# A change to a kernel

A Trainium2 kernel in raw Bass. Each change is traced through the code before it is run; then its result is given, and at the end why.

## The inputs

The reference program's inputs, by name, type and shape:

~~~text
x: float32 [32, 512, 256]
adj: float32 [32, 512, 512]
L0_gnn_W: float32 [256, 256]
L0_gnn_b: float32 [256]
L0_gnn_bn_weight: float32 [256]
L0_gnn_bn_bias: float32 [256]
L0_gnn_res_weight: float32 []
L1_gnn_Wq: float32 [256, 256]
L1_gnn_Wk: float32 [256, 256]
L1_gnn_Wv: float32 [256, 256]
L1_gnn_Wo: float32 [256, 256]
L1_gnn_bo: float32 [256]
L2_gnn_epsilon: float32 []
L2_gnn_W1: float32 [256, 1024]
L2_gnn_b1: float32 [1024]
L2_gnn_rms_weight: float32 [1024]
L2_gnn_W2: float32 [1024, 256]
L2_gnn_b2: float32 [256]
L3_gnn_W: float32 [256, 256]
L3_gnn_a: float32 [4, 128]
~~~

## The kernel

This version passes the check below. Parts that the changes do not touch are left out, as marked.

~~~python
import concourse.bass as bass
from concourse import mybir
from contextlib import ExitStack
import numpy as np
P = 128
G, N, D = 32, 512, 256
T = N // P
K = D // P
H1, DH1 = 8, 32
HID = 1024
KH = HID // P
H3, DH3 = 4, 64
LN_EPS, BN_EPS, RMS_EPS = 1e-5, 1e-5, 1e-6
SLOPE = 0.2
ROW_SHIFT = 3 * DH1
ROW_LOW = 32
# ... lines 17 to 19 left out
RING = 4
LEAD = 2
E_SHIFT, Z_MAX, Y_MIN = 40.0, 95.0, -126.0
class Signal:
    def __init__(self, sem, per, unit=1):
        self.sem, self.per, self.unit = sem, per * unit, unit
    def upto(self, g, k):
        return self.sem, g.loop * (g.step * self.per) + (g.off * self.per + k * self.unit)
class Graph:
    def __init__(self, loop, off=0, step=1):
        self.loop, self.off, self.step = loop, off, step
# ... lines 31 to 36 left out
    def index(self):
        return self.loop * self.step + self.off
    def below(self, n):
        return isinstance(self.loop, int) and self.index() < n
def first(g):
    return g.below(1)
# ... lines 43 to 65 left out
def gnn_stack(nc, x, adjT, w0T, b0, bn_w, bn_b, res_w, wqT, wkT, wvT, woT, bo, eps, w1, b1, rms_w, w2, b2,
              w3, att, adj, out):
    f32, bf16, f32r = mybir.dt.float32, mybir.dt.bfloat16, mybir.dt.float32r
    ALU, ACT, AX = mybir.AluOpType, mybir.ActivationFunctionType, mybir.AxisListType
    ctx = ExitStack()
    with ctx:
        def sb(name, *shape, dt=f32):
            return ctx.enter_context(nc.sbuf_tensor(name, list(shape), dt))
        def signal(name, per=1, unit=1):
            return Signal(ctx.enter_context(nc.semaphore(name)), per, unit)
# ... lines 76 to 79 left out
        ident = sb("ident", P, P)
        ones = sb("ones", P, P)
        minus_half = sb("minus_half", P, T)
        sel3 = sb("sel3", ROW_LOW + H3, H3, P, dt=f32r)
        u_parts = sb("u_parts", ROW_LOW + H3, N, dt=f32r)
        e_shift = sb("e_shift", P, 2)
        w0_s, wo_s, w3_s = (sb(n, P, K, D) for n in ("w0_s", "wo_s", "w3_s"))
        wq_s, wk_s, wv_s = (sb(n, P, 2, K, D, dt=f32r) for n in ("wq_s", "wk_s", "wv_s"))
        self_at = w0_s[:, :, :].rearrange("p k (b n) -> p (k b) n", n=P)
        w1_s = sb("w1_s", P, 2, K, HID, dt=f32r)
        w2_s = sb("w2_s", P, KH, D)
        bo_s, b2_s = (sb(n, P, D) for n in ("bo_s", "b2_s"))
        b1_s = sb("b1_s", P, KH)
        rms_s = sb("rms_s", P, KH)
        resw_s = sb("resw_s", P, 1)
        eps_s = sb("eps_s", P, 1)
        eps_ident = sb("eps_ident", P, P)
        half_rms = sb("half_rms", P, KH)
        att_w = sb("att_w", P, K, ROW_LOW + H3)
# ... lines 99 to 103 left out
        bnw_s, bnb_s = bn_c[:, 5, :], bn_c[:, 6, :]
# ... lines 105 to 107 left out
        a_o = sb("a_o", P, T, D)
        a_at = sb("a_at", P, 2, N)
# ... lines 110 to 114 left out
        k_parts = sb("k_parts", P, H1, N, dt=f32r)
        v1 = sb("v1", P, T * H1 // 2, 3, DH1)
# ... lines 117 to 120 left out
        att1T = sb("att1T", P, K, N)
        rden1 = sb("rden1", P, N)
        b0_s = rden1[:, 0:D]
# ... lines 124 to 127 left out
        hsq = sb("hsq", P, RING, N)
        p3T = sb("p3T", P, T, N)
        ms = sb("ms", P, T)
        rrms = sb("rrms", P, T)
        diag = sb("diag", P, T, P)
        x3 = sb("x3", P, T, D)
        v3 = sb("v3", P, T * H3, DH3 + 1)
# ... lines 135 to 147 left out
        att_s = x_mid[:, 0:2, :].rearrange("p a b -> p (a b)").rearrange("p (h d) -> p h d", h=H3)
        att_t = x_mid[:, 2, :].rearrange("p (h d) -> p h d", h=H3)
        def two(t, a, b):
            return t[:, a:b, :].rearrange("p (c a) (b d) -> p c (a b) d", c=2, d=D)
        c_at = pT
        c_x, c_xres = two(hid, 0, 4), two(hid, 4, 8)
        c_o, c_sq = two(hsq, 0, 4), two(p3T, 0, 4)
        c_h, c_hT = a_h, b_at[:, K:2 * K, :]
        c_hs = [[a_xbo[:, 2 * q:2 * q + 2, :] for q in range(2)],
                [diag[:, :, :].rearrange("p (b c) n -> p b (c n)", b=2), row_buf[:, :].rearrange("p (b d) -> p b d", b=2)]]
# ... lines 158 to 172 stand in the diff
        c_eye = signal("c_eye")
        c_deg_sum = signal("c_deg_sum")
        c_deg_in = signal("c_deg_in", 2)
# ... lines 176 to 202 left out
        w_high = signal("w_high", 5)
        w_low = signal("w_low", 5)
# ... lines 205 to 257 left out
        def first_pass(eng, parts):
            def step(s, par):
                for ahead, part in parts:
                    g = Graph(s.loop, s.off + ahead, s.step)
                    if not isinstance(s.loop, int) or 0 <= g.index() < G:
                        part(g, (par + ahead) % 2)
            for n in range(-4, 2):
                step(Graph(n), n % 2)
            with eng.Fori(1, G // 2 - 2) as i:
                for o in range(2):
                    step(Graph(i, o, 2), o)
            for n in range(G - 4, G + 1):
                step(Graph(n), n % 2)
        block = ctx.enter_context(nc.Block())
        @block.sync
# ... lines 273 to 293 stand in the diff
                sp.dma_start(c_x[:, par], nodes(x, g)).then_inc(c_x_in[par].sem, 16)
            def load_at(g, par):
                if not g.below(2):
                    sp.wait_ge(*c_agg.upto(g.plus(-1), 0))
                sp.dma_start(c_at[:, par], nodes(adjT, g)).then_inc(c_at_in[par].sem, 16)
            def store_res(g, par):
                sp.wait_ge(*c_xres_ok.upto(g, 1))
                sp.dma_start(nodes(x_res, g), c_xres[:, par]).then_inc(c_xres_out[par].sem, 16)
            def store_o(g, par):
                sp.wait_ge(*c_o_ok.upto(g, 1))
                sp.dma_start(nodes(pre_bn, g), c_o[:, par]).then_inc(c_o_out[par].sem, 16)
# ... lines 305 to 315 stand in the diff
            def load_a(g):
                if not first(g):
                    sp.wait_ge(*lns["a"]["h"].upto(g, 0))
                    sp.wait_ge(*a_xbo_ok.upto(g, 0))
                sp.dma_start(a_o[:, :, :], nodes(pre_bn, g)).then_inc(a_x_in.sem, 16)
                if not first(g):
                    sp.wait_ge(*a_filled[0].upto(g.plus(-1), 1))
                sp.dma_start(a_xr[:, :, :], nodes(x_res, g)).then_inc(a_x_in.sem, 16)
            def load_at(q):
                def f(g):
                    if q or not first(g):
                        sp.wait_ge(*a_mask_ok.upto(g, q))
                    sp.dma_start(a_at[:, :, :], nodes(adjT, g)[:, 2 * q:2 * q + 2, :]).then_inc(a_at_in.sem, 16)
                return f
# ... lines 330 to 339 left out
            def sort_parts(u, dst, srcs):
                def f(g):
                    r = DH1
                    p, n = a_unit(u)
                    sp.wait_ge(*a_copied[p].upto(g, n + 1))
                    for c, src in enumerate(srcs):
                        for i in range(P // r):
                            sp.dma_start(dst[c * r:(c + 1) * r, i::P // r, :].bitcast(f32),
                                         src[i * r:(i + 1) * r]).then_inc(a_qk_in.sem, 16)
                return f
            def put_shift(g):
                sp.wait_ge(*o_copied.upto(g, 1))
                for h in range(H1):
                    sp.dma_start(q_parts[ROW_SHIFT:ROW_SHIFT + 1, h, :].bitcast(f32),
                                 shiftT[h:h + 1, :].bitcast(f32)).then_inc(a_shift_in.sem, 16)
            second_pass(sp, {
                "a.load": load_a, **{f"a.load{q}": load_at(q) for q in range(2)}, "b.load": load_b,
                "p.sortq": sort_parts(U_Q, q_parts, (q_high.bitcast(f32), q_high.bitcast(f32), q_low)),
                "p.sortk": sort_parts(U_K, k_parts, (k_high.bitcast(f32), k_low, k_high.bitcast(f32))),
                "a.putshift": put_shift, "h.store": store})
            sp.wait_ge(b_stored.sem, G * 16)
        @block.gpsimd
        def _(pool):
# ... lines 363 to 389 stand in the diff
                pool.wait_ge(*lns[s]["ve"].upto(g, 1))
                power(ln[s]["rs"][:, :, 0], ln[s]["ve"][:, :, 0], T).then_inc(lns[s]["rs"].sem, 1)
            def add_o(g, par):
                pool.wait_ge(*c_o_ok.upto(g, 1))
                if not first(g):
                    pool.wait_ge(*c_added[1 - par].upto(g.half(), 2 * par))
                nc.gpsimd.tensor_tensor(sum_o[:, :, :], sum_o[:, :, :], c_o[:, par], ALU.add).then_inc(c_added[par].sem, 1)
            def add_sq(g, par):
                pool.wait_ge(*c_sq_ok.upto(g, 1))
                nc.gpsimd.tensor_tensor(sum_sq[:, :, :], sum_sq[:, :, :], c_sq[:, par], ALU.add).then_inc(c_added[par].sem, 1)
            def degree_power(g, par):
                pool.wait_ge(*c_deg_ok.upto(g, 1))
                power(c_deg[:, 3, :], c_deg[:, 1, :], T).then_inc(c_pow.sem, 1)
                pool.wait_ge(*c_deg_in.upto(g, 2))
                pool.wait_ge(*c_pow.upto(g, 1))
# ... lines 405 to 411 stand in the diff
                pool.wait_ge(*a_x1_step.upto(g, 3))
                if not first(g):
                    pool.wait_ge(*o_copied.upto(g, 0))
                nc.gpsimd.tensor_tensor(a_xbo[:, :, :], a_o[:, :, :], bo_s[:, None, :].broadcast_to([P, T, D]),
                                        ALU.add).then_inc(a_xbo_ok.sem, 1)
            def b_bias(g):
                pool.wait_ge(*lns["b"]["h"].upto(g, 1))
                nc.gpsimd.tensor_tensor(x_mid[:, :, :], x_mid[:, :, :], b2_s[:, None, :].broadcast_to([P, T, D]),
                                        ALU.add).then_inc(b_xb2_ok.sem, 1)
# ... lines 421 to 424 left out
            def a_mask(h):
                def f(g):
                    pool.wait_ge(*a_copied[0].upto(g, U_ST // 2 + h + 1))
                    if h < 1:
                        pool.wait_ge(*a_mask_ok.upto(g, 1))
                    half = pT[:, h % 2, 0:2]
                    nc.gpsimd.tensor_tensor(half, half, node_edge[:, 0:2, :], ALU.mult).then_inc(a_masked[0].sem, 1)
                return f
            def b_sumsq(t):
                def f(g):
                    for done in ((0, 1) if t == 1 else (t,)):
                        p, n = b_unit(V_HID + done)
                        pool.wait_ge(*b_copied[p].upto(g, n + 1))
                    if t > 1:
                        pool.wait_ge(*b_summed.upto(g, t - 1))
                    nc.gpsimd.tensor_tensor(hsum[:, :], hsum[:, :] if t > 1 else hsq[:, 0, :], hsq[:, t % RING, :],
                                            ALU.add).then_inc(b_summed.sem, 1)
                return f
            second_pass(pool, {
                "p.rstd": lambda g: rstd("a", g), "b.rstd": lambda g: rstd("b", g), "b.rstd3": lambda g: rstd("d", g),
                "a.bias": a_bias, "b.bias": b_bias, "b.rrms": b_ms,
                **{f"a.mask{h}": a_mask(h) for h in range(H1)}, **{f"b.sumsq{t}": b_sumsq(t) for t in range(1, KH)}})
        @block.scalar
        def _(act):
            def normalise(s, g, dst, src):
                act.wait_ge(*lns[s]["sh"].upto(g, 1))
                for t in range(T):
# ... lines 452 to 468 stand in the diff
                for t in range(T):
                    src = (obank if t < 2 else bank[2])[:, (t % 2) * D:(t % 2 + 1) * D]
                    i = nc.scalar.activation(c_o[:, par, t, :], src, ACT.Copy, scale=c_dis[:, par, t:t + 1])
                i.then_inc(c_o_ok.sem, 1)
            def square(g, par):
                act.wait_ge(*c_o_ok.upto(g, 1))
                nc.scalar.activation(c_sq[:, par], c_o[:, par], ACT.Square).then_inc(c_sq_ok.sem, 1)
            def copy_hT(g, par):
                act.wait_ge(*c_hT_sum.upto(g, 1))
                nc.scalar.activation(c_hT[:, :, :], pair[0][:, :, :], ACT.Copy).then_inc(c_hT_ok.sem, 1)
            def scale_lin(g, par):
                act.wait_ge(*c_dis_ok.upto(g, 1))
                for q in range(2):
                    act.wait_ge(*c_biased.upto(g, q + 1))
# ... lines 483 to 489 stand in the diff
                nc.scalar.activation(dst, pair[p][:, :, :], func, **more).then_inc(a_copied[p].sem, 1)
            def a_high(i, u, high):
                def f(g):
                    p, n = a_unit(u)
                    act.wait_ge(*a_filled[p].upto(g, n + 1))
                    if not first(g):
                        act.wait_ge(*a_qk_in.upto(g, 0))
                    nc.scalar.activation(high, pair[p][:, :, :], ACT.Copy).then_inc(a_high_ok.sem, 1)
                return f
            def a_v(g):
# ... lines 500 to 503 left out
                nc.scalar.activation(v1[:, :, 0::2, :], pair[p][:, :, :].rearrange("p a (h c d) -> p (a h) c d", c=2, d=DH1),
                                     ACT.Copy).then_inc(a_copied[p].sem, 1)
            def a_turn(g):
                p, n = a_unit(U_HT)
                act.wait_ge(*a_filled[p].upto(g, n + 1))
                if not g.below(LEAD):
                    act.wait_ge(*b_filled[b_unit(V_HID + KH - 1)[0]].upto(g.plus(-LEAD), b_unit(V_HID + KH - 1)[1] + 1))
                nc.scalar.activation(hT[:, 0], pair[p][:, :, :], ACT.Copy).then_inc(a_turned.sem, 1)
            def a_shift(g):
                act.wait_ge(*shift_sum.upto(g, 1))
                nc.scalar.activation(shiftT[:, :], obank[0:H1, :], ACT.Copy).then_inc(o_copied.sem, 1)
            def a_exp(h, q):
                def f(g):
                    if h >= 2:
                        act.wait_ge(*a_used.upto(g, 2 * (h // 2 - 1) + q + 1))
                    a_take(g, U_ST + 2 * h + q, pT[:, h % 2, 2 * q:2 * q + 2, :], ACT.Exp, scale=DH1 ** -0.5)
# ... lines 520 to 534 left out
            def b_take(g, u, dst, func=ACT.Copy, src=None, **more):
                p, n = b_unit(u)
                act.wait_ge(*b_filled[p].upto(g, n + 1))
                nc.scalar.activation(dst, bank[p][:, :] if src is None else src, func, **more).then_inc(b_copied[p].sem, 1)
            def b_hid(t):
                def f(g):
                    p, n = b_unit(V_HID + t)
                    act.wait_ge(*b_filled[p].upto(g, n + 1))
                    if t >= RING:
                        act.wait_ge(*b_summed.upto(g, max(1, t - RING)))
                    nc.scalar.activation(hid[:, t, :], bank[p][:, :], ACT.Identity, bias=b1_s[:, t:t + 1])
                    nc.scalar.activation(hsq[:, t % RING, :], bank[p][:, :], ACT.Square,
                                         bias=b1_s[:, t:t + 1]).then_inc(b_copied[p].sem, 1)
                return f
            def b_tanhs(n):
                def f(g):
                    for t in (2 * n, 2 * n + 1):
                        act.wait_ge(*b_norm.upto(g, t + 1))
                        if t >= RING:
                            act.wait_ge(*b_gated.upto(g, t - RING + 1))
                        nc.scalar.activation(hsq[:, t % RING, :], hid[:, t, :], ACT.Tanh,
                                             scale=half_rms[:, t:t + 1]).then_inc(b_tanh.sem, 1)
                return f
            def b_agg(j):
                def f(g):
                    p, n = b_unit(V_AGG + j)
                    act.wait_ge(*b_filled[p].upto(g, n + 1))
                    if j == 0 and (not isinstance(g.loop, int) or g.below(G - LEAD + 1)):
                        p_, n_ = a_unit(U_V)
                        act.wait_ge(*a_filled[p_].upto(g.plus(LEAD - 1), n_ + 1))
                    nc.scalar.activation(hT[:, 0, j, :], bank[p][:, :], ACT.Copy).then_inc(b_agg_high.sem, 1)
# ... lines 566 to 576 left out
            def b_exps(g):
                act.wait_ge(*b_keys.upto(g, 1))
                keys = slice(ROW_LOW, ROW_LOW + H3)
                nc.scalar.activation(vT[0], yk, ACT.Exp, bias=e_shift[keys, 0:1]).then_inc(b_key_exps.sem, 1)
# ... lines 581 to 585 left out
                nc.scalar.activation(u_parts[0:H3], zq, ACT.Exp, bias=e_shift[0:H3, 1:2], scale=1.0 - SLOPE).then_inc(b_query.sem, 1)
                act.wait_ge(*b_query.upto(g, 1))
                nc.scalar.activation(zq, zq, ACT.Exp, bias=e_shift[0:H3, 1:2],
                                     scale=1.0 - SLOPE).then_inc(b_query.sem, 1)
            second_pass(act, {
                "p.norm": lambda g: normalise("a", g, a_h, a_o), "b.norm": b_normalise,
# ... lines 592 to 595 left out
                **{f"b.aggc{j}": b_agg(j) for j in range(K)},
                **{f"b.hidc{t}": b_hid(t) for t in range(KH)}, **{f"b.tanh{n}": b_tanhs(n) for n in range(4)},
                **{f"b.flip3c{j}": b_copy(V_HT, d_hT, j) for j in range(K)},
# ... lines 599 to 627 stand in the diff
                i.then_inc(lns[s]["st"].sem, 1)
                dve.wait_ge(*lns[s]["st"].upto(g, 1))
                st, mv, q4 = ln[s]["st"], ln[s]["mv"], ln[s]["rs"]
                nc.vector.tensor_tensor(mv[:, :, 0], st[:, :, 1], st[:, :, 4], ALU.add)
                nc.vector.scalar_tensor_tensor(out=mv[:, :, 1], in0=st[:, :, 2], scalar=D * LN_EPS, in1=st[:, :, 5],
                                               op0=ALU.add, op1=ALU.add)
                nc.vector.tensor_tensor(ln[s]["sh"][:, :, 0], st[:, :, 1], st[:, :, 4],
                                        ALU.subtract).then_inc(lns[s]["mv"].sem, 1)
                dve.wait_ge(*lns[s]["mv"].upto(g, 1))
                nc.vector.scalar_tensor_tensor(out=q4[:, :, 0], in0=ln[s]["sh"][:, :, 0], scalar=0.25,
                                               in1=ln[s]["sh"][:, :, 0], op0=ALU.mult,
                                               op1=ALU.mult).then_inc(lns[s]["mv"].sem, 1)
                dve.wait_ge(*lns[s]["mv"].upto(g, 2))
                nc.vector.scalar_tensor_tensor(out=ln[s]["ve"][:, :, 0], in0=mv[:, :, 1], scalar=1.0 / D,
                                               in1=q4[:, :, 0], op0=ALU.mult, op1=ALU.add).then_inc(lns[s]["ve"].sem, 1)
            def shift(s, g):
                dve.wait_ge(*lns[s]["rs"].upto(g, 1))
                nc.vector.scalar_tensor_tensor(out=ln[s]["sh"][:, :, 0], in0=ln[s]["mv"][:, :, 0], scalar=-0.5,
                                               in1=ln[s]["rs"][:, :, 0], op0=ALU.mult,
                                               op1=ALU.mult).then_inc(lns[s]["sh"].sem, 1)
            def eye(g, par):
# ... lines 649 to 658 left out
            def degrees(g, par):
                dve.wait_ge(*c_nat_in[par].upto(g.half(), 2))
                if not first(g):
                    dve.wait_ge(*c_dis_ok.upto(g, 0))
                for q in range(2):
                    i = nc.vector.tensor_reduce(c_deg[:, 1, 2 * q:2 * q + 2], c_nat[par][q], AX.X, ALU.add)
                i.then_inc(c_deg_sum.sem, 1)
                dve.wait_ge(*c_deg_sum.upto(g, 1))
                nc.vector.tensor_scalar(c_deg[:, 0, :], c_deg[:, 1, :], 1.0, 0.0, ALU.add, ALU.is_equal).then_inc(c_deg_in.sem, 1)
                dve.wait_ge(*c_deg_in.upto(g, 1))
                nc.vector.tensor_scalar(c_deg[:, 2, :], c_deg[:, 0, :], -1.0, 1.0, ALU.mult, ALU.add).then_inc(c_deg_in.sem, 1)
                nc.vector.scalar_tensor_tensor(out=c_deg[:, 1, :], in0=c_deg[:, 1, :], scalar=1.0, in1=c_deg[:, 0, :],
# ... lines 671 to 681 stand in the diff
                    dve.wait_ge(*c_lin.upto(g, q + 1))
# ... lines 683 to 689 stand in the diff
            nc.vector.tensor_scalar(mean, obank[:, 0:K], rows, None, ALU.mult).then_inc(bn_steps.sem, 1)
            dve.wait_ge(bn_steps.sem, 1)
            nc.vector.tensor_tensor(square_, mean, mean, ALU.mult).then_inc(bn_steps.sem, 1)
            dve.wait_ge(bn_steps.sem, 2)
            nc.vector.scalar_tensor_tensor(out=var, in0=obank[:, K:2 * K], scalar=rows, in1=square_, op0=ALU.mult,
                                           op1=ALU.subtract).then_inc(bn_steps.sem, 1)
            dve.wait_ge(bn_steps.sem, 3)
            nc.vector.tensor_scalar(var, var, 0.0, BN_EPS, ALU.max, ALU.add).then_inc(bn_steps.sem, 1)
            dve.wait_ge(bn_pow.sem, 1)
            nc.vector.tensor_tensor(power_, power_, bnw_s, ALU.mult).then_inc(bn_steps.sem, 1)
            dve.wait_ge(bn_steps.sem, 5)
            nc.vector.tensor_tensor(square_, mean, power_, ALU.mult).then_inc(bn_steps.sem, 1)
            dve.wait_ge(bn_steps.sem, 6)
            nc.vector.tensor_tensor(bn_c[:, 4, :], bnb_s, square_, ALU.subtract).then_inc(bn_steps.sem, 1)
# ... lines 704 to 711 left out
            def a_ln(g):
# ... lines 713 to 716 left out
                nc.vector.tensor_tensor(a_o[:, :, :], a_o[:, :, :], bn_scale[:, None, :].broadcast_to(wide),
                                        ALU.mult).then_inc(a_x1_step.sem, 1)
                dve.wait_ge(*a_x1_step.upto(g, 1))
                nc.vector.tensor_tensor(a_o[:, :, :], a_o[:, :, :], bn_shift[:, None, :].broadcast_to(wide),
                                        ALU.add).then_inc(a_x1_step.sem, 1)
                dve.wait_ge(*a_x1_step.upto(g, 2))
                nc.vector.scalar_tensor_tensor(out=a_o[:, :, :], in0=a_o[:, :, :], scalar=0.0, in1=a_xr[:, :, :],
                                               op0=ALU.max, op1=ALU.add).then_inc(a_x1_step.sem, 1)
                dve.wait_ge(*a_x1_step.upto(g, 3))
                stats("a", g, a_o)
            def a_edges(q):
                def f(g):
                    dve.wait_ge(*a_at_in.upto(g, q + 1))
                    if not first(g):
                        dve.wait_ge(*a_masked[q].upto(g, 0))
                    nc.vector.tensor_scalar(node_edge[:, 2 * q:2 * q + 2, :], a_at[:, :, :], 0.0, None,
                                            ALU.not_equal).then_inc(a_mask_ok.sem, 1)
                return f
            def a_turn_low(g):
                p, n = a_unit(U_HT)
                dve.wait_ge(*a_turned.upto(g, 1))
                nc.vector.tensor_tensor(hT[:, 1], pair[p][:, :, :], hT[:, 0].bitcast(f32), ALU.subtract).then_inc(a_copied[p].sem, 1)
            def b_agg_low(j):
                def f(g):
                    p, n = b_unit(V_AGG + j)
                    dve.wait_ge(*b_agg_high.upto(g, j + 1))
                    nc.vector.tensor_tensor(hT[:, 1, j, :], bank[p][:, :], hT[:, 0, j, :].bitcast(f32),
                                            ALU.subtract).then_inc(b_copied[p].sem, 1)
                return f
            def a_low(i, u, high, low_part):
                def f(g):
                    p, n = a_unit(u)
                    dve.wait_ge(*a_high_ok.upto(g, i + 1))
                    if not first(g):
                        dve.wait_ge(*a_used.upto(g, 0))
                    nc.vector.tensor_tensor(low_part.bitcast(f32r), pair[p][:, :, :], high.bitcast(f32),
                                            ALU.subtract).then_inc(a_copied[p].sem, 1)
                return f
            def a_mask(h):
                def f(g):
                    dve.wait_ge(*a_copied[1].upto(g, U_ST // 2 + h + 1))
                    dve.wait_ge(*a_mask_ok.upto(g, 2))
                    half = pT[:, h % 2, 2:4]
                    nc.vector.tensor_tensor(half, half, node_edge[:, 2:4, :], ALU.mult).then_inc(a_masked[1].sem, 1)
# ... lines 761 to 763 left out
                def f(g):
                    p, n = a_unit(U_NAT + 2 * h + q)
                    dve.wait_ge(*a_filled[p].upto(g, n + 1))
                    nc.vector.tensor_reduce(minus_max[:, t, 2 * two_heads:2 * two_heads + 2], pair[p][:, :, :], AX.X, ALU.max,
                                            negate=True).then_inc(a_copied[p].sem, 1)
                return f
            def a_div(k):
                def f(g):
                    dve.wait_ge(*o_copied.upto(g, 1 + H1 // 4 * (k + 1)))
                    nc.vector.reciprocal(rden1[:, :], rden1[:, :]).then_inc(a_rden.sem, 1)
                    dve.wait_ge(*a_rden.upto(g, k + 1))
                    nc.vector.tensor_tensor(att1T[:, k, :], att1T[:, k, :], rden1[:, :], ALU.mult).then_inc(a_divided.sem, 1)
# ... lines 776 to 816 left out
                def f(g):
                    p, c = b_unit(V_RB)
                    dve.wait_ge(*b_filled[p].upto(g, c + 1))
                    for t in (2 * n, 2 * n + 1):
                        nc.vector.tensor_tensor(hid[:, t, :], hid[:, t, :], bank[p][:, :], ALU.mult).then_inc(b_norm.sem, 1)
                return f
            def b_silu(n):
                def f(g):
                    for t in (2 * n, 2 * n + 1):
                        dve.wait_ge(*b_tanh.upto(g, t + 1))
                        done = b_gated if t < KH - 1 else b_copied[b_unit(V_RB)[0]]
                        nc.vector.scalar_tensor_tensor(out=hid[:, t, :], in0=hsq[:, t % RING, :], scalar=1.0,
                                                       in1=hid[:, t, :], op0=ALU.add, op1=ALU.mult).then_inc(done.sem, 1)
                return f
            def b_x3(q):
                def f(g):
                    dve.wait_ge(*b_xb2_ok.upto(g, 1))
                    if not first(g):
                        dve.wait_ge(*b_stored.upto(g, 0))
                    p, n = b_unit(V_OUT + q)
                    dve.wait_ge(*b_filled[p].upto(g, n + 1))
                    nc.vector.tensor_tensor(x3[:, 2 * q:2 * q + 2, :], bank[p][:, :].rearrange("p (b d) -> p b d", d=D),
                                            x_mid[:, 2 * q:2 * q + 2, :], ALU.add).then_inc(b_copied[p].sem, 1)
# ... lines 840 to 845 left out
            def b_factors(g):
# ... lines 847 to 850 left out
                nc.vector.tensor_reduce(top[keys, 0:1], bank[p][keys, :], AX.X, ALU.max, negate=True).then_inc(b_top.sem, 1)
                dve.wait_ge(*b_top.upto(g, 1))
                nc.vector.tensor_scalar(yk, bank[p][keys, :], top[keys, 0:1], Y_MIN, ALU.add, ALU.max).then_inc(b_keys.sem, 1)
                nc.vector.tensor_scalar(zq, bank[p][0:H3, :], top[0:H3, 0:1], Z_MAX, ALU.subtract,
                                        ALU.min).then_inc(b_copied[p].sem, 1)
            def b_vcol(g):
# ... lines 857 to 859 left out
                nc.vector.tensor_copy(v3[:, :, DH3], bank[p][:, 0:T * H3]).then_inc(b_copied[p].sem, 1)
            def b_query_low(g):
                dve.wait_ge(*b_query.upto(g, 2))
                nc.vector.tensor_tensor(u_parts[ROW_LOW:ROW_LOW + H3], zq, u_parts[0:H3].bitcast(f32),
                                        ALU.subtract).then_inc(b_u_parts.sem, 1)
            def b_weigh(i):
                def f(g):
# ... lines 867 to 872 left out
                    nc.vector.tensor_tensor(v3[:, heads, 0:DH3], bank[p][:, :].rearrange("p (h d) -> p h d", d=DH3),
                                            factor[:, :, None].broadcast_to([P, 2 * H3, DH3]), ALU.mult).then_inc(b_copied[p].sem, 1)
# ... lines 875 to 888 left out
            def b_head(h):
                def f(g):
# ... lines 891 to 893 left out
                    nc.vector.reciprocal(rden3[:, h % 2], o[:, :, DH3:DH3 + 1]).then_inc(b_rden.sem, 1)
# ... lines 895 to 902 left out
            second_pass(dve, {
# ... lines 904 to 907 left out
                "b.stats": b_ln, "b.center": lambda g: shift("b", g), "b.edges": b_edges, "b.eye": b_eyes, "b.ms": b_ms, "b.diag": b_diags,
                "b.stats3": d_ln, "b.center3": lambda g: shift("d", g), "b.factors": b_factors, "b.vcol": b_vcol, "b.low": b_query_low,
                **{f"b.v3c{i}": b_weigh(i) for i in halves},
                **{f"b.scale{n}": b_scale(n) for n in range(4)}, **{f"b.silu{n}": b_silu(n) for n in range(4)},
                **{f"b.x3{q}": b_x3(q) for q in halves},
                **{f"h.prob{h}": b_prob(h) for h in heads3},
# ... lines 914 to 927 stand in the diff
                    for t in (2 * q, 2 * q + 1):
                        for k in range(K):
                            i = nc.tensor.matmul(pair[1][:, t // 2, (t % 2) * D:(t % 2 + 1) * D],
                                                 c_hT[:, k, t * P:(t + 1) * P], w0_s[:, k, :], start=k == 0, stop=k == K - 1)
                    i.then_inc(c_lin.sem, 1)
            def turn(g, par):
                pe.wait_ge(*lns["c"]["h"].upto(g, 1))
                if not first(g):
# ... lines 936 to 951 left out
            for par in range(2):
                pe.wait_ge(c_added[par].sem, G)
            pe.wait_ge(*c_o_ok.upto(Graph(G), 0))
            for n, s in enumerate((sum_o, sum_sq)):
# ... lines 956 to 958 left out
                                             start=t == 0, stop=t == T - 1)
                i.then_inc(c_sums.sem, 1)
            pe.wait_ge(bn_steps.sem, 8)
# ... lines 962 to 967 stand in the diff
                    pe.wait_ge(*a_copied[p].upto(g, n))
                return pair[p], a_filled[p].sem
            def b_free(g, u):
                p, n = b_unit(u)
                if n or not first(g):
# ... lines 973 to 988 left out
                def f(g):
                    if j == 0:
                        pe.wait_ge(*a_copied[0].upto(g, 1))
                    dst, full = a_free(g, u)
                    i = product(dst[:, j, :], lambda x, k: w[:, x, k, j * P:(j + 1) * P], lambda y, k: hT[:, y, k, :])
                    if j == K - 1:
                        i.then_inc(full, 1)
                return f
            def a_v(q):
                def f(g):
                    dst, full = a_free(g, U_V)
                    for t in (2 * q, 2 * q + 1):
                        i = product(dst[:, t // 2, (t % 2) * D:(t % 2 + 1) * D], lambda x, k: hT[:, x, k, t * P:(t + 1) * P],
                                    lambda y, k: wv_s[:, y, k, :])
                    if q == 1:
                        i.then_inc(full, 1)
# ... lines 1005 to 1074 left out
                def f(g):
                    if t == 0:
                        for j in range(K):
                            pe.wait_ge(*b_copied[j].upto(g, 1))
                    dst, full = b_free(g, V_HID + t)
                    i = product(dst[:, :], lambda x, k: w1_s[:, x, k, t * P:(t + 1) * P], lambda y, k: hT[:, y, k, :])
                    i.then_inc(full, 1)
# ... lines 1082 to 1105 left out
                def f(g):
                    if k == 0:
                        pe.wait_ge(*lns["d"]["h"].upto(g, 1))
                    dst, full = b_free(g, V_HT + k)
                    flip(dst, d_h, k).then_inc(full, 1)
                return f
            def b_v3(q):
                def f(g):
                    dst, full = b_free(g, V_V3 + q)
                    for t in (2 * q, 2 * q + 1):
                        for k in range(K):
                            i = nc.tensor.matmul(dst[:, (t % 2) * D:(t % 2 + 1) * D], d_hT[:, k, t * P:(t + 1) * P],
                                                 w3_s[:, k, :], start=k == 0, stop=k == K - 1)
                    i.then_inc(full, 1)
# ... lines 1120 to 1135 left out
                def f(g):
                    pe.wait_ge(*b_u_parts.upto(g, 1))
                    dst, full = b_free(g, V_HEAD + 2 * h)
                    nc.tensor.matmul(dst[:, :], sel3[:, h, :], u_parts[0:ROW_LOW + H3, :], start=True, stop=True).then_inc(full, 1)
# ... lines 1140 to 1164 left out
def kernel(**inputs):
# ... lines 1166 to 1179 left out
    aps = [nc.dram_tensor(n, a.shape, mybir.dt.from_np(a.dtype), kind="ExternalInput").ap() for n, a in arrays.items()]
    aps.append(nc.dram_tensor("out_0", (G, N, D), mybir.dt.float32, kind="ExternalOutput").ap())
    gnn_stack(nc, *aps)
    return _run(nc, [arrays], core_ids=[0]).results[0]["out_0"]
~~~

## The check

Each version is built for the chip and then run in the instruction-level simulator with its race detector on. The run must end, and the outputs must be finite and agree with the reference within bounds. A version can fail by a data race, a semaphore race, a deadlock, NaN or inf, wrong values, a read of memory that it has not written, or a refusal by the build. The simulator fills memory that was never written with NaN and refuses most reads of bytes that still belong to an earlier tile.

## Change 1, to the kernel above

~~~diff
--- before.py
+++ after.py
@@ -158,15 +158,17 @@
         c_nat = [[att1T[:, :, :], a_at[:, :, :]],
                  [t[:, :, :].rearrange("p (k b) d -> p k (b d)", k=2) for t in (a_o, x_mid)]]
         sum_o, sum_sq = x3, b_at[:, 0:K, :].rearrange("p k (b d) -> p (k b) d", d=D)
-        raw = [a_o[:, i * K:(i + 1) * K, :] for i in range(2)]
-        raw.append(diag[:, :, :].rearrange("p (k b) n -> p k (b n)", k=K))
-        raw1 = [att1T[:, :, :].rearrange("p k n -> p (k n)"), a_at[:, :, :].rearrange("p k n -> p (k n)")]
+        raw = [p3T[:, i, :].rearrange("p (k d) -> p k d", k=K) for i in range(3)]
+        raw1 = [hsq[:, 2 * k:2 * k + 2, :].rearrange("p a n -> p (a n)") for k in range(K)]
         pair = [ctx.enter_context(nc.psum_tensor(f"pair{i}", [P, 2, N], f32)) for i in range(2)]
         obank = ctx.enter_context(nc.psum_tensor("obank", [P, N], f32))
         bank = [ctx.enter_context(nc.psum_tensor(f"bank{i}", [P, N], f32)) for i in range(3)]
-        n_loads = 19
+        n_loads = 11
         weights_in = signal("weights_in", n_loads, 16)
-        consts = signal("consts", 16)
+        w_first = signal("w_first", 3, 16)
+        w_raw = signal("w_raw", 3 + K, 16)
+        consts = signal("consts", 8)
+        late = signal("late", 7)
         setup = signal("setup", 11)
         c_x_in = [signal(f"c_x_in{i}", 1, 16) for i in range(2)]
         c_at_in = [signal(f"c_at_in{i}", 1, 16) for i in range(2)]
@@ -273,21 +275,8 @@
         def _(sp):
             def bcast(v, n):
                 return v.rearrange("(a n) -> a n", a=1).broadcast_to([P, n])
-            loads = [(w, s[:, :, :]) for w, s in ((w0T, w0_s), (wqT, raw[0]), (wkT, raw[1]), (wvT, raw[2]), (woT, wo_s),
-                                                  (w3, w3_s), (w2, w2_s))]
-            for w, s in loads:
-                sp.dma_start(s, w.rearrange("(k p) n -> p k n", p=P)).then_inc(weights_in.sem, 16)
-            for k in range(K):
-                sp.dma_start(raw1[k], w1[k * P:(k + 1) * P, :]).then_inc(weights_in.sem, 16)
-            for v, s in ((b0, b0_s), (bo, bo_s), (b2, b2_s)):
-                sp.dma_start(s[:, :], bcast(v, D)).then_inc(weights_in.sem, 16)
-            for v, s in ((bn_w, bnw_s), (bn_b, bnb_s)):
-                sp.dma_start(s[:, :], v).then_inc(weights_in.sem, 16)
-            sp.dma_start(resw_s[:, :], bcast(res_w, 1)).then_inc(weights_in.sem, 16)
-            sp.dma_start(eps_s[:, :], bcast(eps, 1)).then_inc(weights_in.sem, 16)
-            sp.dma_start(b1_s[:, :], b1).then_inc(weights_in.sem, 16)
-            sp.dma_start(rms_s[:, :], rms_w).then_inc(weights_in.sem, 16)
-            sp.dma_start(att_s[:, :, :].rearrange("p h d -> p (h d)"), bcast(att, H3 * 2 * DH3)).then_inc(weights_in.sem, 16)
+            def turned(w):
+                return w.rearrange("(k p) n -> p k n", p=P)
             def load_x(g, par):
                 if not g.below(2):
                     sp.wait_ge(*c_xres_ok.upto(g.plus(-1), 0))
@@ -305,11 +294,40 @@
             def load_nat(g, par):
                 if not g.below(2):
                     sp.wait_ge(*c_deg_sum.upto(g.plus(-1), 0))
-                elif first(g):
-                    sp.wait_ge(w_low.sem, 5)
                 for q in range(2):
                     sp.dma_start(c_nat[par][q], nodes(adj, g)[:, 2 * q:2 * q + 2, :]).then_inc(c_nat_in[par].sem, 16)
-            first_pass(sp, [(1, load_at), (2, load_nat), (-1, store_o), (4, load_x), (2, store_res)])
+            def load_rest(g, par):
+                if first(g):
+                    for w, t in ((woT, wo_s), (w3, w3_s), (w2, w2_s)):
+                        sp.dma_start(t[:, :, :], turned(w)).then_inc(weights_in.sem, 16)
+                    for v, t in ((bo, bo_s), (b2, b2_s)):
+                        sp.dma_start(t[:, :], bcast(v, D)).then_inc(weights_in.sem, 16)
+                    for v, t in ((bn_w, bnw_s), (bn_b, bnb_s), (b1, b1_s), (rms_w, rms_s)):
+                        sp.dma_start(t[:, :], v).then_inc(weights_in.sem, 16)
+                    sp.dma_start(eps_s[:, :], bcast(eps, 1)).then_inc(weights_in.sem, 16)
+                if isinstance(g.loop, int) and g.index() == G - 1:
+                    sp.wait_ge(*c_deg_sum.upto(g, 1))
+                    sp.dma_start(att_s[:, :, :].rearrange("p h d -> p (h d)"), bcast(att, H3 * 2 * DH3)).then_inc(weights_in.sem, 16)
+            def later(load):
+                def f(g, par):
+                    if not g.below(2):
+                        load(g, par)
+                return f
+            load_x(Graph(0), 0)
+            sp.dma_start(w0_s[:, :, :], turned(w0T)).then_inc(w_first.sem, 16)
+            sp.dma_start(b0_s[:, :], bcast(b0, D)).then_inc(w_first.sem, 16)
+            sp.dma_start(resw_s[:, :], bcast(res_w, 1)).then_inc(w_first.sem, 16)
+            load_x(Graph(1), 1)
+            load_nat(Graph(0), 0)
+            load_at(Graph(0), 0)
+            for w, t in zip((wqT, wkT, wvT), raw):
+                sp.dma_start(t, turned(w)).then_inc(w_raw.sem, 16)
+            for k in range(K):
+                sp.dma_start(raw1[k], w1[k * P:(k + 1) * P, :]).then_inc(w_raw.sem, 16)
+            load_nat(Graph(1), 1)
+            load_at(Graph(1), 1)
+            first_pass(sp, [(1, later(load_at)), (2, later(load_nat)), (-1, store_o), (4, later(load_x)), (2, store_res),
+                            (0, load_rest)])
             for par in range(2):
                 sp.wait_ge(c_o_out[par].sem, G // 2 * 16)
                 sp.wait_ge(c_xres_out[par].sem, G // 2 * 16)
@@ -363,27 +381,28 @@
             nc.gpsimd.memset(ident[:, :], 0.0).then_inc(consts.sem, 1)
             nc.gpsimd.memset(ones[:, :], 1.0).then_inc(consts.sem, 1)
             nc.gpsimd.memset(minus_half[:, :], -0.5).then_inc(consts.sem, 1)
-            nc.gpsimd.memset(sel3[:, :, :].bitcast(f32), 0.0).then_inc(consts.sem, 1)
+            nc.gpsimd.memset(e_shift[:, 0:1], E_SHIFT).then_inc(consts.sem, 1)
+            nc.gpsimd.memset(e_shift[:, 1:2], -E_SHIFT).then_inc(consts.sem, 1)
             nc.gpsimd.memset(sum_o[:, :, :], 0.0).then_inc(consts.sem, 1)
             nc.gpsimd.memset(sum_sq[:, :, :], 0.0).then_inc(consts.sem, 1)
-            nc.gpsimd.memset(v1[:, :, 1, :], 1.0).then_inc(consts.sem, 1)
-            nc.gpsimd.memset(v3[:, :, DH3:DH3 + 1], 1.0).then_inc(consts.sem, 1)
-            nc.gpsimd.memset(e_shift[:, 0:1], E_SHIFT).then_inc(consts.sem, 1)
-            nc.gpsimd.memset(e_shift[:, 1:2], -E_SHIFT).then_inc(consts.sem, 1)
-            pool.wait_ge(consts.sem, 10)
-            nc.gpsimd.memset(k_parts[ROW_SHIFT:ROW_SHIFT + 1, :, :].bitcast(f32), 1.0).then_inc(consts.sem, 1)
-            pool.wait_ge(consts.sem, 11)
-            for n, r in enumerate((0, ROW_LOW)):
-                rows = sel3[r:r + H3, :, :]
-                pool.wait_ge(consts.sem, 11 + n)
-                nc.gpsimd.affine_select(out=rows, in_=rows.bitcast(f32), compare_op=ALU.not_equal, fill=1.0, base=0,
-                                        pattern=[[-1, H3], [0, P]], channel_multiplier=1).then_inc(consts.sem, 1)
-            pool.wait_ge(consts.sem, 13)
-            nc.gpsimd.memset(u_parts[:, :].bitcast(f32), 0.0).then_inc(consts.sem, 1)
-            pool.wait_ge(consts.sem, 14)
+            pool.wait_ge(consts.sem, 7)
             nc.gpsimd.affine_select(out=ident[:, :], in_=ident[:, :], compare_op=ALU.not_equal, fill=1.0, base=0,
                                     pattern=[[-1, P]], channel_multiplier=1).then_inc(consts.sem, 1)
-            pool.wait_ge(consts.sem, 15)
+            pool.wait_ge(consts.sem, 8)
+            def late_consts(g, par):
+                if first(g):
+                    nc.gpsimd.memset(sel3[:, :, :].bitcast(f32), 0.0).then_inc(late.sem, 1)
+                    nc.gpsimd.memset(v1[:, :, 1, :], 1.0).then_inc(late.sem, 1)
+                    nc.gpsimd.memset(v3[:, :, DH3:DH3 + 1], 1.0).then_inc(late.sem, 1)
+                    nc.gpsimd.memset(u_parts[:, :].bitcast(f32), 0.0).then_inc(late.sem, 1)
+                    pool.wait_ge(late.sem, 4)
+                    nc.gpsimd.memset(k_parts[ROW_SHIFT:ROW_SHIFT + 1, :, :].bitcast(f32), 1.0).then_inc(late.sem, 1)
+                    for n, r in enumerate((0, ROW_LOW)):
+                        rows = sel3[r:r + H3, :, :]
+                        pool.wait_ge(late.sem, 5 + n)
+                        nc.gpsimd.affine_select(out=rows, in_=rows.bitcast(f32), compare_op=ALU.not_equal, fill=1.0, base=0,
+                                                pattern=[[-1, H3], [0, P]], channel_multiplier=1).then_inc(late.sem, 1)
+                    pool.wait_ge(late.sem, 7)
             def power(out_ap, in_ap, n):
                 return nc.gpsimd.tensor_tensor(out_ap, in_ap, minus_half[:, 0:n], ALU.pow)
             def rstd(s, g):
@@ -405,7 +424,8 @@
                 if not g.below(2):
                     pool.wait_ge(*c_o_ok.upto(g.plus(-1), 0))
                 nc.gpsimd.tensor_tensor(c_dis[:, par, :], c_deg[:, 3, :], c_deg[:, 2, :], ALU.mult).then_inc(c_dis_ok.sem, 1)
-            first_pass(pool, [(3, lambda g, par: rstd("c", g)), (1, degree_power), (-1, add_o), (-1, add_sq)])
+            first_pass(pool, [(3, lambda g, par: rstd("c", g)), (1, degree_power), (-1, add_o), (-1, add_sq), (0, late_consts)])
+            pool.wait_ge(late.sem, 7)
             pool.wait_ge(bn_steps.sem, 4)
             power(bn_c[:, 3, :], bn_c[:, 2, :], K).then_inc(bn_pow.sem, 1)
             def a_bias(g):
@@ -452,17 +472,21 @@
                     i = nc.scalar.activation(dst[:, t, :], src[:, t, :], ACT.Relu, bias=ln[s]["sh"][:, t, :],
                                              scale=ln[s]["rs"][:, t, :])
                 i.then_inc(lns[s]["h"].sem, 1)
-            act.wait_ge(weights_in.sem, n_loads * 16)
-            for w, src in zip((wq_s, wk_s, wv_s), raw):
-                nc.scalar.activation(w[:, 0], src, ACT.Copy).then_inc(w_high.sem, 1)
-            for k in range(K):
-                nc.scalar.activation(w1_s[:, 0, k], raw1[k], ACT.Copy).then_inc(w_high.sem, 1)
+            def split_high(g, par):
+                if first(g):
+                    act.wait_ge(w_raw.sem, (3 + K) * 16)
+                    for w, src in zip((wq_s, wk_s, wv_s), raw):
+                        nc.scalar.activation(w[:, 0], src, ACT.Copy).then_inc(w_high.sem, 1)
+                    for k in range(K):
+                        nc.scalar.activation(w1_s[:, 0, k], raw1[k], ACT.Copy).then_inc(w_high.sem, 1)
             def norm(g, par):
                 if not first(g):
                     act.wait_ge(*c_xres_ok.upto(g, 0))
                 normalise("c", g, c_h, c_x[:, par, :, :])
             def scale_o(g, par):
                 act.wait_ge(*c_agg.upto(g, 1))
+                if first(g):
+                    act.wait_ge(w_low.sem, 5)
                 if not g.below(2):
                     act.wait_ge(*c_o_out[par].upto(g.half(), 0))
                     act.wait_ge(*c_added[par].upto(g.half(), 0))
@@ -483,7 +507,7 @@
                     for t in (2 * q, 2 * q + 1):
                         i = nc.scalar.activation(c_hs[par][q][:, t % 2, :], c_hs[par][q][:, t % 2, :], ACT.Copy, scale=c_dis[:, par, t:t + 1])
                 i.then_inc(c_hs_ok.sem, 1)
-            first_pass(act, [(-1, scale_o), (-1, square), (1, scale_lin), (2, copy_hT), (3, norm)])
+            first_pass(act, [(-1, scale_o), (-1, square), (1, scale_lin), (2, copy_hT), (3, norm), (1, split_high)])
             def a_take(g, u, dst, func=ACT.Copy, **more):
                 p, n = a_unit(u)
                 act.wait_ge(*a_filled[p].upto(g, n + 1))
@@ -599,29 +623,13 @@
                 **{f"a.headc{n}": a_head(n) for n in range(H1 // 2)}, "b.exps": b_exps})
         @block.vector
         def _(dve):
-            dve.wait_ge(weights_in.sem, n_loads * 16)
-            dve.wait_ge(consts.sem, 15)
-            nc.vector.tensor_scalar(eps_ident[:, :], ident[:, :], eps_s[:, 0:1], None, ALU.mult).then_inc(setup.sem, 1)
-            nc.vector.tensor_scalar(half_rms[:, :], rms_s[:, :], 0.5, None, ALU.mult).then_inc(setup.sem, 1)
-            dve.wait_ge(setup.sem, 2)
-            for t in range(KH):
-                nc.vector.tensor_scalar(w2_s[:, t, :], w2_s[:, t, :], half_rms[:, t:t + 1], None, ALU.mult)
-            nc.vector.memset(att_w[:, :, :], 0.0).then_inc(setup.sem, 1)
-            dve.wait_ge(setup.sem, 3)
-            n = 3
-            for s in range(2):
-                for k in range(K):
-                    if n > 3:
-                        dve.wait_ge(setup.sem, n)
-                    nc.vector.tensor_tensor(att_t[:, :, :], w3_s[:, k, :].rearrange("p (h d) -> p h d", d=DH3),
-                                            att_s[:, :, s * DH3:(s + 1) * DH3], ALU.mult).then_inc(setup.sem, 1)
-                    dve.wait_ge(setup.sem, n + 1)
-                    nc.vector.tensor_reduce(att_w[:, k, s * ROW_LOW:s * ROW_LOW + H3], att_t[:, :, :], AX.X, ALU.add).then_inc(setup.sem, 1)
-                    n += 2
-            for n, (w, src) in enumerate([(w, raw[i]) for i, w in enumerate((wq_s, wk_s, wv_s))]
-                                         + [(w1_s[:, :, k], raw1[k]) for k in range(K)]):
-                dve.wait_ge(w_high.sem, n + 1)
-                nc.vector.tensor_tensor(w[:, 1], src, w[:, 0].bitcast(f32), ALU.subtract).then_inc(w_low.sem, 1)
+            dve.wait_ge(consts.sem, 8)
+            def split_low(g, par):
+                if first(g):
+                    for n, (w, src) in enumerate([(w, raw[i]) for i, w in enumerate((wq_s, wk_s, wv_s))]
+                                                 + [(w1_s[:, :, k], raw1[k]) for k in range(K)]):
+                        dve.wait_ge(w_high.sem, n + 1)
+                        nc.vector.tensor_tensor(w[:, 1], src, w[:, 0].bitcast(f32), ALU.subtract).then_inc(w_low.sem, 1)
             def stats(s, g, src):
                 for t in range(T):
                     i = nc.vector.bn_stats(out=ln[s]["st"][:, t, :], in_=src[:, t, :])
@@ -671,11 +679,15 @@
                                                op0=ALU.add, op1=ALU.add).then_inc(c_deg_ok.sem, 1)
             def residual(g, par):
                 dve.wait_ge(*lns["c"]["h"].upto(g, 1))
+                if first(g):
+                    dve.wait_ge(w_first.sem, 3 * 16)
                 if not g.below(2):
                     dve.wait_ge(*c_xres_out[par].upto(g.half(), 0))
                 nc.vector.scalar_tensor_tensor(out=c_xres[:, par], in0=c_h[:, :, :], scalar=resw_s[:, 0:1],
                                                in1=c_x[:, par], op0=ALU.mult, op1=ALU.add).then_inc(c_xres_ok.sem, 1)
             def bias_lin(g, par):
+                if first(g):
+                    dve.wait_ge(w_first.sem, 3 * 16)
                 if not g.below(2):
                     dve.wait_ge(*c_agg.upto(g.plus(-1), 0))
                 for q in range(2):
@@ -683,7 +695,25 @@
                     nc.vector.tensor_tensor(c_hs[par][q], pair[1][:, q, :].rearrange("p (b d) -> p b d", d=D),
                                             b0_s[:, None, :].broadcast_to([P, 2, D]), ALU.add).then_inc(c_biased.sem, 1)
             first_pass(dve, [(3, c_stats), (2, residual), (1, degrees), (1, bias_lin), (3, lambda g, par: shift("c", g)),
-                             (1, eye)])
+                             (1, eye), (1, split_low)])
+            dve.wait_ge(weights_in.sem, n_loads * 16)
+            nc.vector.tensor_scalar(eps_ident[:, :], ident[:, :], eps_s[:, 0:1], None, ALU.mult).then_inc(setup.sem, 1)
+            nc.vector.tensor_scalar(half_rms[:, :], rms_s[:, :], 0.5, None, ALU.mult).then_inc(setup.sem, 1)
+            dve.wait_ge(setup.sem, 2)
+            for t in range(KH):
+                nc.vector.tensor_scalar(w2_s[:, t, :], w2_s[:, t, :], half_rms[:, t:t + 1], None, ALU.mult)
+            nc.vector.memset(att_w[:, :, :], 0.0).then_inc(setup.sem, 1)
+            dve.wait_ge(setup.sem, 3)
+            n = 3
+            for s in range(2):
+                for k in range(K):
+                    if n > 3:
+                        dve.wait_ge(setup.sem, n)
+                    nc.vector.tensor_tensor(att_t[:, :, :], w3_s[:, k, :].rearrange("p (h d) -> p h d", d=DH3),
+                                            att_s[:, :, s * DH3:(s + 1) * DH3], ALU.mult).then_inc(setup.sem, 1)
+                    dve.wait_ge(setup.sem, n + 1)
+                    nc.vector.tensor_reduce(att_w[:, k, s * ROW_LOW:s * ROW_LOW + H3], att_t[:, :, :], AX.X, ALU.add).then_inc(setup.sem, 1)
+                    n += 2
             dve.wait_ge(c_sums.sem, 2)
             rows = 1.0 / (G * N)
             mean, square_, var, power_ = (bn_c[:, i, :] for i in range(4))
@@ -914,14 +944,15 @@
                 **{f"h.head{h}": b_head(h) for h in heads3}})
         @block.tensor
         def _(pe):
-            pe.wait_ge(weights_in.sem, n_loads * 16)
-            pe.wait_ge(setup.sem, 11)
+            pe.wait_ge(consts.sem, 8)
             def flip(dst, src, k):
                 for t in range(T):
                     i = nc.tensor.transpose(dst[:, t * P:(t + 1) * P], src[:, t, k * P:(k + 1) * P], ident[:, :])
                 return i
             def lin(g, par):
                 pe.wait_ge(*c_hT_ok.upto(g, 1))
+                if first(g):
+                    pe.wait_ge(w_first.sem, 3 * 16)
                 if not first(g):
                     pe.wait_ge(*c_biased.upto(g, 0))
                 for q in range(2):
@@ -962,6 +993,7 @@
             nc.tensor.matmul(obank[:, :], ones[:, :], diag[:, :, :].rearrange("p t n -> p (t n)"), start=True,
                              stop=True).then_inc(bn_spread.sem, 1)
             pe.wait_ge(bn_steps.sem, 9)
+            pe.wait_ge(setup.sem, 11)
             def a_free(g, u):
                 p, n = a_unit(u)
                 if n or not first(g):
~~~

### Trace

1. Hunks in order.
- Aliases: `raw` moves to `p3T[:, 0..2]`, `raw1` to `hsq` in slot pairs. `n_loads` 19→11; new `w_first` (3), `w_raw` (5), `late` (7); `consts` 16→8.
- sync: the load block is removed. A prologue issues x0, w0/b0/res_w, x1, nat0, at0, the raws, nat1, at1. `later(...)` filters the loop, `load_rest` joins at offset 0, and the `w_low` wait goes from `load_nat`.
- gpsimd: early memsets shrink; `late_consts` joins at offset 0, with a wait on `late` 7 after the pass.
- scalar: `split_high` at offset 1; `scale_o` waits for `w_low` 5.
- vector: `split_low` at offset 1; `w_first` waits in `residual` and `bias_lin`; the setup block moves behind the pass.
- tensor: `consts` 8 at the top, `w_first` in `lin`, `setup` 11 before the second pass.

2. Shapes. `p3T[:, i, :]` holds 512 floats, viewed as [P,2,256], which is what `turned(wqT)` supplies. `hsq[:, 2*k:2*k+2, :]` holds 1024 floats = HID, for k=0 slots 0–1 and for k=1 slots 2–3. The destinations w[:,0] and w1_s[:,0,k] have matching shapes, all in SBUF.

3. Counts.
- `weights_in`: woT, w3, w2 (3), bo, b2 (5), bn_w, bn_b, b1, rms_w (9), eps (10), att (11), agreeing with 11.
- `w_raw`: 3+K = 5 transfers against a wait of 80.
- `w_first`: w0, b0, res_w, a wait of 48.
- `consts`: ident, ones, minus_half, two e_shift, sum_o, sum_sq = 7, then the select makes 8.
- `late`: four memsets, k_parts 5, selects 6 and 7, waits 4, 5, 6, 7.
- `setup`: 2+1+8 = 11.
The DMA groups are awaited only at their full totals, so no partial count can mislead. The Trainium skill's page "DMA: Bandwidth & Descriptors" says only the full increment proves the data landed; these waits take the full one.

4. Does any graph get loaded twice or never? Prologue steps run -4..1, the Fori covers i=1..13 (steps 2..27), and the tail 28..32. Explicit loads cover graphs 0 and 1. `load_x` offset 4 skips steps -4, -3 and takes graph 2 at step -2. `load_nat` offset 2 takes graph 2 at step 0; `load_at` offset 1 takes graph 2 at step 1. In the Fori `below` is false because the loop value is not an int, so `later` always loads. `first` fires only for index 0: `load_rest` and `late_consts` at step 0, the splits at step -1. `load_rest`'s final branch fires at step 31, a tail int. Each load occurs once, with its original parity.

5. Do the raws collide with first-pass data? `c_o` is all of `hsq` and `c_sq` all of `p3T`. The first writer is `scale_o(0)` at step 1, after `act.wait_ge(w_low.sem, 5)`. `square(0)` follows on the same engine and waits for `c_o_ok`. Those five increments come from the last readers, the subtracts in `split_low`; each needed `w_high`, hence the scalar reads too. Both conflicts close there. The removed `w_low` wait in `load_nat` guarded a_at and a_o as raws. They no longer are, and att1T, a_at, a_o and x_mid have no earlier printed user.

6. Can the splits deadlock? Scalar at step -1 runs scale_lin(0), copy_hT(1), norm(2), split_high. Vector at step -1 runs c_stats(2), residual(1), degrees(0), bias_lin(0), shift(2), eye(0), split_low. norm(2) wants residual(1) and shift(2), both ahead of split_low. scale_lin(0) wants bias_lin(0), also ahead, and degree_power(0), which gpsimd issues at step -1. split_low then wants w_high, which needs only the already issued raw DMAs. scale_o(0) at step 1 wants w_low from vector step -1. No cycle through the printed lines.

7. Sync waits. load_x(2) at step -2 wants c_xres_ok 1, residual(0) at vector step -2; that waits for w_first 48, issued before. load_nat(2) at step 0 wants c_deg_sum 1, degrees(0) at vector step -1. load_at(2) at step 1 wants c_agg 1, whose inputs at0, nat0 and w0 are issued. store_res(2) at step 0 wants c_xres_ok 3, from vector step 0, which needs x2 and norm(2), available. The queue moves.

8. The att load goes into x_mid[:,0:2], half of c_nat[1]. At step 31 it waits `c_deg_sum.upto(g, 1)` = 32, that is degrees(31), whose reads had waited for nat(31). Graph 31 has parity 1 and is the last user. degrees(31) sits in vector step 30, which needs nothing from sync step 31. Vector meets `weights_in` 176 only after its pass, so neither side blocks. att_t in x_mid[:,2] is written by vector after its own degrees reads, behind that same DMA. Could the second pass write x_mid during the setup reads? `b_bias` needs lns b, downstream of the tensor engine, which waits for `setup` 11. `load_a` writes a_o and a_xr; a_xr's declaration and load_b's body are left out, so a hidden alias cannot be checked.

9. First-pass constants. `rstd` uses minus_half and `add_o` uses sum_o on gpsimd after consts 8. Transposes use ident, with consts 8 waited for on tensor. Vector waits for 8 too. w0_s, b0_s and resw_s are read in `lin`, `bias_lin` and `residual`, all after 48. The body of `eye` is left out; ident, its likely constant, is covered by consts 8.

10. Second-pass constants. sel3, v1, v3, u_parts and k_parts are complete at `late` 7, waited on by gpsimd before the `power` that increments `bn_pow`; vector waits for `bn_pow`, and tensor waits for `bn_steps` 9 after it. So b_weigh's v3 writes, b_exps' u_parts writes and the sel3 matmul come after. The memsets touch k_parts from partition 96 and whole tensors, none of them a printed first-pass alias.

11. Weights for the second pass. wq/wk/wv/w1 halves: scalar waits for w_low 5 before c_o_ok, and tensor waits for all c_o_ok. wo, w2, w3, b1, bo and b2: vector waits for `weights_in` 176, then setup 11 gates tensor; scalar's b1_s reads follow b_filled. gpsimd's bo_s read follows `a_x1_step`, incremented by vector after that wait. bnw_s is read on vector after the same wait. Ordered.

12. Is setup itself circular? It needs weights_in, ident and its own steps. Tensor's c_sums precedes its setup wait, and vector's BN steps follow setup, so bn_steps 8 and 9 are reachable. The name `load_at` is captured before the later sync redefinition, and `bcast` is in scope.

13. Weighing. No fault found in printed lines. The riskiest new access is the late att DMA into x_mid, closed by `sp.wait_ge(*c_deg_sum.upto(g, 1))`; next are the raws under c_o and c_sq, closed by `act.wait_ge(w_low.sem, 5)`. The remaining doubt is a race through left-out aliases. The forecast is a pass.

Verdict before the run: it passes the check (chance of passing: 85 in 100).

### Result

The version passed the check. It also gave the right result on a Trainium2 chip.

## Why change 1 passed

A near version failed with a data race:

~~~text
RaceCondition: Serialization hazard (Pool instruction with Q7 core 6 writing SBUF partitions 96-111 then Pool instruction with Q7 core 0 writing SBUF partitions 96-111): the earlier instruction is Pool instruction #24 and engine Pool is only synchronized with Pool instructions through #20 when the current instruction issues; two Q7 cores both reading, or both writing, the same 16 SBUF partitions at the same time can corrupt data and hang the Pool engine (seen on trn2 hardware). Make the Pool engine wait for the earlier instruction's completion before it issues the current one.
Earlier instruction:
[cut]
~~~

From that version to this one:

~~~diff
--- before.py
+++ after.py
@@ -396,4 +396,5 @@
                     nc.gpsimd.memset(v3[:, :, DH3:DH3 + 1], 1.0).then_inc(late.sem, 1)
                     nc.gpsimd.memset(u_parts[:, :].bitcast(f32), 0.0).then_inc(late.sem, 1)
+                    pool.wait_ge(late.sem, 4)
                     nc.gpsimd.memset(k_parts[ROW_SHIFT:ROW_SHIFT + 1, :, :].bitcast(f32), 1.0).then_inc(late.sem, 1)
                     for n, r in enumerate((0, ROW_LOW)):
@@ -402,4 +403,5 @@
                         nc.gpsimd.affine_select(out=rows, in_=rows.bitcast(f32), compare_op=ALU.not_equal, fill=1.0, base=0,
                                                 pattern=[[-1, H3], [0, P]], channel_multiplier=1).then_inc(late.sem, 1)
+                    pool.wait_ge(late.sem, 7)
             def power(out_ap, in_ap, n):
                 return nc.gpsimd.tensor_tensor(out_ap, in_ap, minus_half[:, 0:n], ALU.pow)
~~~

The easiest place to break is `late_consts` on the Pool queue. `memset(k_parts[ROW_SHIFT:ROW_SHIFT + 1, ...])` starts at partition 96 (3 * 32), and cores are counted from the operand's start, so core 0 writes there. The full-height memsets of `v1` and `v3` have core 6 on partitions 96-111.

The message states the deciding rule: two Q7 cores must not both write, or both read, the same 16 partitions at once. The GPSIMD skill page supplies the mechanism: consecutive Pool instructions are no barrier between cores.

`pool.wait_ge(late.sem, 4)` waits for all four memsets before the shifted one. Without it, the near version stopped with core 6 then core 0 on 96-111, synchronized only through #20 while the earlier instruction was #24. The message names no tensors; the pair is likely `v1` or `v3`, then `k_parts`, since `sel3` and `u_parts` have only 36 partitions.

The other added line, `pool.wait_ge(late.sem, 7)`, likely guards the select starting at partition 32 against the next full-height Pool work; that line alone was not run. The earlier kernel had `pool.wait_ge(consts.sem, 10)` before the shifted memset and `pool.wait_ge(consts.sem, 13)` right after the two `sel3` selects.

The trace in hindsight. The forecast was right. Step 13 decided it, but named the `att` DMA as the riskiest access. Step 3 counted the `late` waits 4, 5, 6, 7 and step 10 noted "k_parts from partition 96", yet no step asked which Q7 core serves that row, so the real risk was closed only by count.

No step that carries the verdict is false, but two descriptions are inexact. Step 10 says that the memsets touch "whole tensors", while those of `v1` and `v3` write one slice of each tensor. Step 8 calls `x_mid[:,0:2]` half of `c_nat[1]`, while it is half of `c_nat[1][1]`. Recounted: 11 loads give 176, 5 raw loads give 80, 3 first loads give 48, setup is 11.

Steps 8 and 9 rested on left-out lines: the `a_xr` declaration, the body of `load_b`, and `eye`, whose constant was guessed. The pass settles these alias doubts for the check, and the chip run gave the right result.

To carry over. When Pool constants are moved or their waits regrouped, take each operand's start partition, count Q7 cores from it, and check that a completion wait separates any two Pool instructions that put different cores on the same 16 partitions.
